# A change to a kernel

A Trainium2 kernel in raw Bass. Each change is traced through the code before it is run; then its result is given, and at the end why.

## The inputs

From the reference program:

~~~python
kernel_name = 'mk_lm_tower_d1_tok_ids256_r4_1782e4'
~~~

The reference program's inputs, by name, type and shape:

~~~text
x: int32 [64, 200]
L0_tok_item_emb: float32 [50001, 64]
L0_tok_pos_emb: float32 [200, 64]
L0_tok_ln0_w: float32 [64]
L0_tok_ln0_b: float32 [64]
L0_tok_cw: float32 [2, 101, 64, 2]
L0_tok_fln_w: float32 [2, 64]
L0_tok_fln_b: float32 [2, 64]
L0_tok_d1_w: float32 [2, 64, 256]
L0_tok_d1_b: float32 [2, 256]
L0_tok_d2_w: float32 [2, 256, 64]
L0_tok_d2_b: float32 [2, 64]
L0_tok_iln_w: float32 [2, 64]
L0_tok_iln_b: float32 [2, 64]
L0_attn_Wq: float32 [64, 512]
L0_attn_Wk: float32 [64, 512]
L0_attn_Wv: float32 [64, 512]
L0_attn_Wo: float32 [512, 64]
L0_ffn_Wr: float32 [64, 8]
L0_ffn_br: float32 [8]
L0_ffn_ln_g: float32 [8, 64]
L0_ffn_ln_b: float32 [8, 64]
L0_ffn_W1: float32 [8, 64, 256]
L0_ffn_b1: float32 [8, 256]
L0_ffn_W2: float32 [8, 256, 64]
L0_ffn_b2: float32 [8, 64]
~~~

## The kernel

This version passes the check below. Parts that the changes do not touch are left out, as marked.

~~~python
from contextlib import ExitStack
import concourse.bass as bass
from concourse import mybir
F32 = mybir.dt.float32
F16 = mybir.dt.float16
I32 = mybir.dt.int32
ALU = mybir.AluOpType
ACT = mybir.ActivationFunctionType
AX_X = mybir.AxisListType.X
RMAX = bass.bass_isa.ReduceOp.max
BATCH = 64
SEQ = 200
HID = 64
DFF = 256
HEADS = 8
EXPERTS = 8
EDIM = 256
LAYERS = 2
P = 128
S = SEQ // 2
TILES = 2 * BATCH
GT = 8
GROUPS = TILES // GT
# ... lines 24 to 29 stand in the diff
CSTEPS = HID // CH
EPS_TOK = 1e-12
EPS_LN = 1e-5
ds = bass.ds
# ... lines 34 to 38 left out
def first(g):
    return isinstance(g, int) and g == 0
# ... lines 41 to 61 left out
def build(nc, x, emb, pos, ln0_w, ln0_b, cw, fln_w, fln_b, d1_w, d1_b, d2_w, d2_b, iln_w, iln_b,
          wq, wk, wv, wo, wr, br, ln_g, ln_b, w1, b1, w2, b2, dft_re, dft_im, eye, selector, iota8,
          kern_dram, out):
    ctx = ExitStack()
    names = {}
    def sem(name):
        if name not in names:
            names[name] = ctx.enter_context(nc.semaphore(name))
        return names[name]
    def sb(stack, name, shape, dt=F32):
# ... lines 72 to 77 stand in the diff
        NHALF, PHALF = sb(ctx, "NHALF", [P, GT]), sb(ctx, "PHALF", [P, GT])
        EPS_T, EPS_L = sb(ctx, "EPS_T", [P, GT]), sb(ctx, "EPS_L", [P, GT])
        D1Z = sb(ctx, "D1Z", [P, LAYERS, 2, DFF])
# ... lines 81 to 92 stand in the diff
        W2S = sb(ctx, "W2S", [P, EXPERTS, 2, HID])
        B1S = sb(ctx, "B1S", [P, EXPERTS, 2])
        B2S = sb(ctx, "B2S", [P, EXPERTS])
        BR = sb(ctx, "BR", [S, EXPERTS])
        SEL = sb(ctx, "SEL", [P, EXPERTS, HID], F16)
        IOTA = sb(ctx, "IOTA", [S, EXPERTS])
        MX = sb(ctx, "MX", [P, 4])
        SC = sb(ctx, "SC", [P, 4])
        with ExitStack() as st:
# ... lines 102 to 107 left out
            GB = sb(st, "GB", [S, LAYERS, HID])
            CW0 = sb(st, "CW0", [S, LAYERS, HID, 2])
            KERN = sb(st, "KERN", [HID, LAYERS, LAGS])
            WX = sb(st, "WX", [HID, 3, HEADS * HID])
            WXT = sb(st, "WXT", [HID, 3, HEADS, 2, HID])
            WO = sb(st, "WO", [HID, HEADS, HID])
            AN = sb(st, "AN", [P, HEADS, HID])
            BN = sb(st, "BN", [P, HEADS, HID])
# ... lines 116 to 118 left out
            LB = sb(st, "LB", [HID, EXPERTS])
            WRN = sb(st, "WRN", [P, EXPERTS])
            MXP = sb(st, "MXP", [P, 4])
            INV = sb(st, "INV", [P, 4])
# ... lines 123 to 131 left out
            SS, RS, RT = (sb(st, f"n_{n}", [S, GT]) for n in ("SS", "RS", "RT"))
# ... lines 133 to 211 left out
            def _(pe):
# ... lines 213 to 228 left out
                for e in range(EXPERTS):
                    for c in range(2):
                        last = nc.tensor.matmul(B1P[:, e, c:c + 1], W1R[:, e, c * P:(c + 1) * P], LB[:, e:e + 1],
                                                start=True, stop=True)
                last.then_inc(sem("b1_done"), 1)
            @block.vector
# ... lines 235 to 258 stand in the diff
                nc.vector.tensor_copy(BN[:], BP_[:]).then_inc(sem("ab_copied"), 1)
                dve.wait_ge(sem("ab_copied"), 2)
                dve.wait_ge(sem("w1_scaled"), 1)
                flat = [AN[:].rearrange("p h d -> p (h d)"), BN[:].rearrange("p h d -> p (h d)"),
                        W1N[:].rearrange("p h d -> p (h d)"), WRN[:]]
# ... lines 264 to 287 stand in the diff
                    xv = xg.rearrange("s (b u) h -> s b u h", u=2)
                    nc.vector.tensor_tensor(xv, xv, POS[:].unsqueeze(1).broadcast_to([S, GT // 2, 2, HID]),
                                            ALU.add).then_inc(sem("pos_added"), 1)
# ... lines 291 to 295 left out
                def scale(g, b):
                    dve.wait_ge(sem("n_sq"), g + 1)
                    count = [NEWTON * g]
                    def link(ins):
                        ins.then_inc(sem("n_newton"), 1)
                        count[0] += 1
                        dve.wait_ge(sem("n_newton"), count[0])
# ... lines 303 to 305 left out
                    link(v.tensor_scalar(RS[:].bitcast(I32), SS[:].bitcast(I32), -0.5, float(0x5F3759DF), ALU.mult, ALU.add))
                    for _ in range(4):
                        link(v.tensor_tensor(RT[:], RS[:], RS[:], ALU.mult))
# ... lines 309 to 323 stand in the diff
                    YP = [pb(st, f"YP{l}_{i}", [S, CH, TILES]) for i in range(NT)]
                    block = st.enter_context(nc.Block())
# ... lines 326 to 361 left out
                with ExitStack() as st:
                    def two(name, shape, dt=F32):
                        return [sb(st, f"{name}{l}_{i}", shape, dt) for i in range(2)]
# ... lines 365 to 371 left out
                    PT = pb(st, f"f_PT{l}", [P, 512])
                    PH = [pb(st, f"f_PH{l}_{i}", [P, 512]) for i in range(4)]
                    PY = [pb(st, f"f_PY{l}_{i}", [P, 512]) for i in range(2)]
                    PR = pb(st, f"f_PR{l}", [S, GT, HID])
# ... lines 376 to 381 stand in the diff
                            nc.vector.reduce_sum(SUM[b][:, k, :], src, AX_X).then_inc(sem(f"f_sum{k}"), 1)
# ... lines 383 to 386 left out
                        def squares(k, g, b):
                            dve.wait_ge(sem(f"f_sq{k}"), gb + g + 1)
                            nc.vector.reduce_sum(SS[b][:, k, :], SQ[b][:, k], AX_X).then_inc(sem(f"f_ss{k}"), 1)
                        def scale(k, g, b, out_):
                            dve.wait_ge(sem(f"f_rs{k}"), gb + g + 1)
                            nc.vector.tensor_tensor(out_, CEN[b][:, k], RS[b][:, k, :].unsqueeze(2).broadcast_to([S, GT, HID]),
                                                    ALU.mult).then_inc(sem(f"f_norm{k}"), 1)
# ... lines 394 to 407 left out
                        def scale_out(g, b):
# ... lines 409 to 412 left out
                            scale(1, g, b, HB[b][:])
                            dve.wait_ge(sem("f_norm1"), gb + g + 1)
                            nc.vector.tensor_tensor(HB[b][:], HB[b][:], LASTW[:].unsqueeze(1).broadcast_to([S, GT, HID]),
# ... lines 416 to 423 stand in the diff
                    @block.scalar
                    def _(act):
                        def square(k, g, b):
                            act.wait_ge(sem(f"f_cen{k}"), gb + g + 1)
                            nc.scalar.activation(SQ[b][:, k], CEN[b][:, k], ACT.Square, scale=HID ** -0.5).then_inc(sem(f"f_sq{k}"), 1)
# ... lines 429 to 434 left out
                        def gelu(g, b):
                            if late(g):
                                act.wait_ge(sem("f_y"), gb + g - 1)
                            for i in range(4):
                                par, c = divmod(i, 2)
# ... lines 440 to 446 stand in the diff
                        def rstd(k, g, b):
                            pool.wait_ge(sem(f"f_ss{k}"), gb + g + 1)
                            nc.gpsimd.tensor_tensor(RS[b][:, k, :], SS[b][:, k, :], EPS_T[0:S, :], ALU.add).then_inc(sem(f"f_var{k}"), 1)
# ... lines 450 to 456 stand in the diff
                            pe.wait_ge(sem("f_norm0"), gb + g + 1)
                            if not first(g):
# ... lines 459 to 480 left out
                        def transpose_out(g, b):
                            pe.wait_ge(sem("f_r"), gb + g + 1)
                            if not first(g):
                                pe.wait_ge(sem("f_cen1"), gb + g)
                            for p in range(GT // 2):
# ... lines 486 to 492 stand in the diff
            SUM, SS, RS = two("a_SUM", [S, PT_]), two("a_SS", [S, PT_]), two("a_RS", [S, PT_])
# ... lines 494 to 504 stand in the diff
            block = st.enter_context(nc.Block())
            def exists(p):
# ... lines 507 to 512 stand in the diff
                    nc.vector.reduce_sum(SUM[b][:], tiles_of(p), AX_X).then_inc(sem("a_sum"), 1)
                    dve.wait_ge(sem("a_sum"), p + 1)
                    nc.vector.scalar_tensor_tensor(CEN[b][:], SUM[b][:].unsqueeze(2).broadcast_to([S, PT_, HID]),
                                                   -1.0 / HID, tiles_of(p), ALU.mult, ALU.add).then_inc(sem("a_cen"), 1)
                def squares(p, b):
                    dve.wait_ge(sem("a_sq"), p + 1)
                    nc.vector.reduce_sum(SS[b][:], SQ[b][:], AX_X).then_inc(sem("a_ss"), 1)
                def scale(p, b):
# ... lines 521 to 523 left out
                    nc.vector.tensor_tensor(XN[b][:], CEN[b][:].unsqueeze(2).broadcast_to([S, PT_, 2, HID]),
# ... lines 525 to 574 stand in the diff
                def rstd(p, b):
                    pool.wait_ge(sem("a_ss"), p + 1)
# ... lines 577 to 583 stand in the diff
                    act.wait_ge(sem("a_cen"), p + 1)
# ... lines 585 to 631 stand in the diff
                    last.then_inc(sem("a_xt"), 1)
                def values(p, b, i):
                    pe.wait_ge(sem("a_l2"), p + 1)
                    if not (isinstance(p, int) and p == 0 and i == 0):
                        pe.wait_ge(sem("a_u_sb"), p * PT_ + i)
# ... lines 637 to 661 stand in the diff
                                                    AT[h % 2][:, bb, jc * SEQ:(jc + 1) * SEQ],
                                                    start=(h == 0 and jc == 0), stop=(h == HEADS - 1 and jc == 1))
                    last.then_inc(sem("a_av"), 1)
                def transpose_out(p, b):
                    pe.wait_ge(sem("a_relu"), p + 1)
# ... lines 667 to 705 stand in the diff
            SUM, SS, RS, RV, VR = (two(f"m_{n}", [S, GT]) for n in ("SUM", "SS", "RS", "RV", "VR"))
            CEN, SQ, XN = two("m_CEN", [S, GT, HID]), two("m_SQ", [S, GT, HID]), two("m_XN", [S, GT, 2, HID])
            H2, L2 = two("m_H2", [P, 2, NC], F16), two("m_L2", [P, 2, NC], F16)
            LOG, EQ, OH1, OH2 = (sb(st, f"m_{n}", [S, GT, EXPERTS]) for n in ("LOG", "EQ", "OH1", "OH2"))
# ... lines 710 to 715 left out
            WT = two("m_WT", [P, 2, NC], F16)
# ... lines 717 to 719 left out
            ACC = two("m_ACC", [P, NC])
# ... lines 721 to 725 left out
            PY = pb(st, "m_PY", [P, 512])
            PW = pb(st, "m_PW", [P, 512])
# ... lines 728 to 730 left out
            def exists(g):
                return not isinstance(g, int) or 0 <= g < GROUPS
            @block.sync
            def _(sp):
                for g in range(GROUPS):
                    sp.wait_ge(sem("m_out"), g + 1)
# ... lines 737 to 743 stand in the diff
                nc.vector.memset(ZERO[:], 0.0).then_inc(sem("m_init"), 1)
                nc.vector.memset(ETILE[:], 2.718281828459045).then_inc(sem("m_init"), 1)
                nc.vector.tensor_copy(EYE16[:], EYE[0:S, 0:S]).then_inc(sem("m_init"), 1)
# ... lines 747 to 749 left out
                def centre(g, b):
                    nc.vector.reduce_sum(SUM[b][:], tiles_of(g), AX_X).then_inc(sem("m_sum"), 1)
                    dve.wait_ge(sem("m_sum"), g + 1)
                    nc.vector.scalar_tensor_tensor(CEN[b][:], SUM[b][:].unsqueeze(2).broadcast_to([S, GT, HID]),
                                                   -1.0 / HID, tiles_of(g), ALU.mult, ALU.add).then_inc(sem("m_cen"), 1)
                def squares(g, b):
                    dve.wait_ge(sem("m_sq"), g + 1)
                    nc.vector.reduce_sum(SS[b][:], SQ[b][:], AX_X).then_inc(sem("m_ss"), 1)
                def scale(g, b):
                    dve.wait_ge(sem("m_rs"), g + 1)
                    nc.vector.tensor_tensor(XN[b][:], CEN[b][:].unsqueeze(2).broadcast_to([S, GT, 2, HID]),
                                            RS[b][:].unsqueeze(2).unsqueeze(3).broadcast_to([S, GT, 2, HID]),
                                            ALU.mult).then_inc(sem("m_norm"), 1)
# ... lines 763 to 767 left out
                def route(g, b, part):
                    step = [NR * g + (0, 7, 13)[part]]
                    def link(ins):
                        ins.then_inc(sem("m_route"), 1)
                        step[0] = step[0] + 1
                        dve.wait_ge(sem("m_route"), step[0])
                    def bc(t):
                        return t[:].unsqueeze(2).broadcast_to([S, GT, EXPERTS])
# ... lines 776 to 788 left out
                    elif part == 1:
# ... lines 790 to 795 left out
                        v.tensor_tensor(DF[:], M2[:], M1[:], ALU.subtract).then_inc(sem("m_diff"), 1)
                    else:
                        dve.wait_ge(sem("m_exp"), g + 1)
# ... lines 799 to 813 stand in the diff
                    dve.wait_ge(sem("m_w"), n + 1)
                    nc.vector.tensor_copy(WBS[e % 2][:], PW[:, 0:NC]).then_inc(sem("m_wbs"), 1)
# ... lines 816 to 870 left out
                    def link(ins):
                        ins.then_inc(sem("m_stat"), 1)
                        step[0] = step[0] + 1
                        pool.wait_ge(sem("m_stat"), step[0])
# ... lines 875 to 882 left out
                    def link(ins):
                        ins.then_inc(sem("m_stat2"), 1)
                        step[0] = step[0] + 1
                        pool.wait_ge(sem("m_stat2"), step[0])
# ... lines 887 to 926 left out
                def square(g, b):
                    act.wait_ge(sem("m_cen"), g + 1)
                    nc.scalar.activation(SQ[b][:], CEN[b][:], ACT.Square, scale=HID ** -0.5).then_inc(sem("m_sq"), 1)
                def high(g, b):
                    act.wait_ge(sem("m_xt"), g + 1)
                    for i in range(2):
                        nc.scalar.copy(H2[b][:, i, :], PT[i][:, 0:NC]).then_inc(sem("m_h2"), 1)
# ... lines 934 to 1062 left out
    consts = {
        "dft_re": (fold * _np.cos(angle)).astype(_np.float32),
        "dft_im": (-fold * _np.sin(angle)).astype(_np.float32),
        "eye": _np.eye(P, dtype=_np.float32),
        "selector": sel,
        "iota8": (_np.arange(EXPERTS) - EXPERTS).astype(_np.float32),
# ... lines 1069 to 1079 left out
~~~

## The check

Each version is built for the chip and then run in the instruction-level simulator with its race detector on. The run must end, and the outputs must be finite and agree with the reference within bounds. A version can fail by a data race, a semaphore race, a deadlock, NaN or inf, wrong values, a read of memory that it has not written, or a refusal by the build. The simulator fills memory that was never written with NaN and refuses most reads of bytes that still belong to an earlier tile.

## Change 1, to the kernel above

~~~diff
--- before.py
+++ after.py
@@ -24,6 +24,7 @@
 NC = GT // 2 * S
 PT_ = 4
 PAIRS = BATCH // 2
+AHEAD = 2
 NBIN = SEQ // 2 + 1
 LAGS = SEQ + S
 CH = 4
@@ -72,6 +73,7 @@
         return stack.enter_context(nc.sbuf_tensor(name, shape, dt))
     def pb(stack, name, shape, dt=F32):
         return stack.enter_context(nc.psum_tensor(name, shape, dt))
+    zs = ExitStack()
     with ctx:
         X = sb(ctx, "X", [P, TILES, HID])
         EYE = sb(ctx, "EYE", [P, P])
@@ -81,12 +83,13 @@
         D2 = sb(ctx, "D2", [P, LAYERS, 2, HID])
         D1B = sb(ctx, "D1B", [P, LAYERS, 2])
         D2B = sb(ctx, "D2B", [P, LAYERS])
+        BSUM = sb(ctx, "BSUM", [P, HID])
         FW = sb(ctx, "FW", [P, LAYERS])
         FB = sb(ctx, "FB", [P, LAYERS])
         LASTW = sb(ctx, "LASTW", [S, HID])
         LASTB = sb(ctx, "LASTB", [S, HID])
         CBIAS = sb(ctx, "CBIAS", [S, LAYERS, HID])
-        AS = sb(ctx, "AS", [P, HEADS, P], F16)
+        AS = sb(ctx, "AS", [P, HEADS, HID], F16)
         BS = sb(ctx, "BS", [P, HEADS, HID], F16)
         W1S = sb(ctx, "W1S", [P, EXPERTS, EDIM], F16)
         WRS = sb(ctx, "WRS", [P, EXPERTS], F16)
@@ -235,24 +238,25 @@
             def _(dve):
                 nc.vector.memset(D1Z[:], 0.0).then_inc(sem("cleared"), 1)
                 for tile, value in ((NHALF, -0.5), (PHALF, 0.5), (EPS_T, EPS_TOK), (EPS_L, EPS_LN)):
-                    nc.vector.memset(tile[:], value).then_inc(sem("consts"), 1)
+                    nc.vector.memset(tile[:], value)
                 dve.wait_ge(sem("small_loads"), n_small)
+                count = [0]
+                def link(ins):
+                    ins.then_inc(sem("prepared"), 1)
+                    count[0] += 1
+                    dve.wait_ge(sem("prepared"), count[0])
                 for l in range(LAYERS):
                     dve.wait_ge(sem("kernel_summed"), l + 1)
-                    nc.vector.tensor_copy(KERN[:, l, :], KP[:, l, 0:LAGS]).then_inc(sem("k_a"), 1)
-                    dve.wait_ge(sem("k_a"), l + 1)
-                    nc.vector.tensor_scalar(KERN[:, l, S - 1:S], KERN[:, l, S - 1:S], 1.0, None,
-                                            ALU.add).then_inc(sem("k_b"), 1)
-                    dve.wait_ge(sem("k_b"), l + 1)
+                    link(nc.vector.tensor_copy(KERN[:, l, :], KP[:, l, 0:LAGS]))
+                    link(nc.vector.tensor_scalar(KERN[:, l, S - 1:S], KERN[:, l, S - 1:S], 1.0, None, ALU.add))
                     nc.vector.tensor_scalar(KERN[:, l, :], KERN[:, l, :], GAIN[:, l:l + 1], None,
                                             ALU.mult).then_inc(sem("kernel_ready"), 1)
-                    nc.vector.tensor_scalar(CBIAS[:, l, :], CW0[:, l, :, 0], 1.0, None, ALU.add).then_inc(sem("cb_a"), 1)
-                    dve.wait_ge(sem("cb_a"), l + 1)
-                    nc.vector.tensor_tensor(CBIAS[:, l, :], CBIAS[:, l, :], GB[:, l, :], ALU.mult).then_inc(sem("cb_b"), 1)
+                    link(nc.vector.tensor_scalar(CBIAS[:, l, :], CW0[:, l, :, 0], 1.0, None, ALU.add))
+                    nc.vector.tensor_tensor(CBIAS[:, l, :], CBIAS[:, l, :], GB[:, l, :], ALU.mult)
                 nc.vector.tensor_tensor(W1N[:], W1N[:], LG[:].unsqueeze(2).broadcast_to([P, EXPERTS, EDIM]),
                                         ALU.mult).then_inc(sem("w1_scaled"), 1)
                 dve.wait_ge(sem("b1_done"), 1)
-                nc.vector.tensor_tensor(B1S[:], B1S[:], B1P[:], ALU.add).then_inc(sem("b1_ready"), 1)
+                nc.vector.tensor_tensor(B1S[:], B1S[:], B1P[:], ALU.add)
                 dve.wait_ge(sem("a_done"), 1)
                 nc.vector.tensor_copy(AN[:], AP_[:]).then_inc(sem("ab_copied"), 1)
                 dve.wait_ge(sem("b_done"), 1)
@@ -264,24 +268,19 @@
                 for i, w in enumerate(flat):
                     nc.vector.reduce_max(MXP[:, i:i + 1], w, AX_X, apply_absolute_value=True).then_inc(sem("maxima"), 1)
                 dve.wait_ge(sem("max_all"), 1)
-                nc.vector.tensor_scalar(MX[:], MX[:], 1e-30, None, ALU.max).then_inc(sem("mx_guard"), 1)
-                dve.wait_ge(sem("mx_guard"), 1)
-                nc.vector.reciprocal(INV[:], MX[:]).then_inc(sem("mx_inv"), 1)
-                nc.vector.tensor_copy(SC[:], MX[:]).then_inc(sem("sc_a"), 1)
-                dve.wait_ge(sem("sc_a"), 1)
-                nc.vector.tensor_scalar(SC[:, 0:1], SC[:, 0:1], float(HID) ** 0.5, None, ALU.mult).then_inc(sem("sc_b"), 1)
-                dve.wait_ge(sem("mx_inv"), 1)
-                dst = [AS[:, :, 0:HID], BS[:], W1S[:], WRS[:]]
+                link(nc.vector.tensor_scalar(MX[:], MX[:], 1e-30, None, ALU.max))
+                nc.vector.tensor_copy(SC[:, 2:4], MX[:, 2:4])
+                nc.vector.tensor_scalar(SC[:, 0:1], MX[:, 0:1], 0.5 * float(HID) ** 0.5, None, ALU.mult)
+                nc.vector.tensor_scalar(SC[:, 1:2], MX[:, 1:2], 0.5, None, ALU.mult)
+                link(nc.vector.reciprocal(INV[:], MX[:]))
+                dst = [AS[:], BS[:], W1S[:], WRS[:]]
                 src = [AN[:], BN[:], W1N[:], WRN[:]]
                 for i in range(4):
-                    nc.vector.tensor_scalar(src[i], src[i], INV[:, i:i + 1], None, ALU.mult).then_inc(sem("normed"), 1)
-                    dve.wait_ge(sem("normed"), i + 1)
-                    nc.vector.tensor_copy(dst[i], src[i]).then_inc(sem("high"), 1)
-                    dve.wait_ge(sem("high"), i + 1)
-                    nc.vector.tensor_tensor(dst[i][HID:], src[i][HID:], dst[i][HID:], ALU.subtract).then_inc(sem("low"), 1)
-                dve.wait_ge(sem("low"), 4)
-                nc.vector.tensor_copy(AS[:, :, HID:], AS[:, :, 0:HID]).then_inc(sem("a_twice"), 1)
-                dve.wait_ge(sem("a_twice"), 1)
+                    link(nc.vector.tensor_scalar(src[i], src[i], INV[:, i:i + 1], None, ALU.mult))
+                    link(nc.vector.tensor_copy(dst[i], src[i]))
+                    nc.vector.tensor_tensor(dst[i][HID:], src[i][HID:], dst[i][HID:], ALU.subtract)
+                link(nc.vector.reduce_sum(BSUM[:], BN[:].rearrange("p h d -> p d h"), AX_X))
+                nc.vector.tensor_scalar(BSUM[:], BSUM[:], 0.5, None, ALU.mult)
                 def centre(g, b):
                     dve.wait_ge(sem(f"gathered{g}"), 16 * GT)
                     xg = X[0:S, g * GT:(g + 1) * GT, :]
@@ -309,15 +308,15 @@
                         link(v.scalar_tensor_tensor(RT[:], RT[:], -0.5, SS[:], ALU.mult, ALU.mult))
                         link(v.scalar_tensor_tensor(RS[:], RT[:], 1.5, RS[:], ALU.add, ALU.mult))
                     v.tensor_tensor(X[0:S, g * GT:(g + 1) * GT, :], CEN[b][:],
-                                    RS[:].unsqueeze(2).broadcast_to([S, GT, HID]), ALU.mult).then_inc(sem("n_out"), 1)
+                                    RS[:].unsqueeze(2).broadcast_to([S, GT, HID]), ALU.mult)
                 for g in range(GROUPS + 1):
                     if g < GROUPS:
                         centre(g, g % 2)
                     if g > 0:
                         scale(g - 1, (g - 1) % 2)
+        Z = sb(zs, "Z", [P, TILES, HID])
         for l in range(LAYERS):
             with ExitStack() as lay:
-                Z = sb(lay, f"Z{l}", [P, TILES, HID])
                 with ExitStack() as st:
                     NT = 4
                     T = [sb(st, f"T{l}_{i}", [S, CH, SEQ]) for i in range(NT)]
@@ -376,6 +375,7 @@
                     block = st.enter_context(nc.Block())
                     gb = l * GROUPS
                     last_layer = l == LAYERS - 1
+                    count = AHEAD if last_layer else GROUPS
                     @block.vector
                     def _(dve):
                         def centre(k, src, g, b):
@@ -416,8 +416,8 @@
                                                     ALU.mult).then_inc(sem("f_lastw"), 1)
                             dve.wait_ge(sem("f_lastw"), g + 1)
                             nc.vector.tensor_tensor(xg, HB[b][:], LASTB[:].unsqueeze(1).broadcast_to([S, GT, HID]),
-                                                    ALU.add).then_inc(sem("f_lastb"), 1)
-                        pipelined(dve, GROUPS, 2, [
+                                                    ALU.add)
+                        pipelined(dve, count, 2, [
                             (lambda g, b: centre(0, Z[0:S, ds(g * GT, GT), :], g, b), 0), (scale_in, 1), (residual, 2),
                             (lambda g, b: squares(0, g, b), 0), (centre_out, 2), (scale_out, 3),
                             (lambda g, b: squares(1, g, b), 2)])
@@ -440,7 +440,7 @@
                                 act.wait_ge(sem("f_h"), 4 * (gb + g) + i + 1)
                                 nc.scalar.activation(G[b][:, par, c, :], PH[i][:, 0:NC], ACT.Gelu,
                                                      bias=D1B[:, l, c:c + 1]).then_inc(sem("f_gelu"), 1)
-                        pipelined(act, GROUPS, 2, [(lambda g, b: square(0, g, b), 0), (affine, 1),
+                        pipelined(act, count, 2, [(lambda g, b: square(0, g, b), 0), (affine, 1),
                                                    (gelu, 1), (lambda g, b: square(1, g, b), 2)])
                     @block.gpsimd
                     def _(pool):
@@ -450,7 +450,7 @@
                             pool.wait_ge(sem(f"f_var{k}"), gb + g + 1)
                             nc.gpsimd.tensor_tensor(RS[b][:, k, :], RS[b][:, k, :], NHALF[0:S, 0:GT],
                                                     ALU.pow).then_inc(sem(f"f_rs{k}"), 1)
-                        pipelined(pool, GROUPS, 2, [(lambda g, b: rstd(0, g, b), 0), (lambda g, b: rstd(1, g, b), 2)])
+                        pipelined(pool, count, 2, [(lambda g, b: rstd(0, g, b), 0), (lambda g, b: rstd(1, g, b), 2)])
                     @block.tensor
                     def _(pe):
                         def transpose_in(g, b):
@@ -486,7 +486,7 @@
                                 last = nc.tensor.transpose(PR[:, 2 * p:2 * p + 2, :], R[b][:, p * S:(p + 1) * S],
                                                            EYE[:])
                             last.then_inc(sem("f_rt"), 1)
-                        pipelined(pe, GROUPS, 2, [(transpose_in, 1), (transpose_out, 2), (up, 1), (down, 1)])
+                        pipelined(pe, count, 2, [(transpose_in, 1), (transpose_out, 2), (up, 1), (down, 1)])
         with ExitStack() as st:
             def two(name, shape, dt=F32):
                 return [sb(st, f"{name}_{i}", shape, dt) for i in range(2)]
@@ -494,11 +494,21 @@
             CEN, SQ, XN = two("a_CEN", [S, PT_, HID]), two("a_SQ", [S, PT_, HID]), two("a_XN", [S, PT_, 2, HID])
             H2, L2 = two("a_H2", [P, NC], F16), two("a_L2", [P, NC], F16)
             U = two("a_U", [S, PT_, HEADS, HID])
-            TS = two("a_TS", [P, NC], F16)
+            TS = two("a_TS", [P, 2, NC], F16)
             AT = two("a_AT", [S, 2, NC])
             RO = two("a_RO", [P, SEQ])
-            PT = pb(st, "a_PT", [P, 512])
+            XS = two("a_XS", [P, 2])
+            CB = two("a_CB", [P, 1])
             PU = pb(st, "a_PU", [P, 512])
+            PT = PU
+            fSUM, fSS, fRS = (sb(st, f"x_{n}", [S, 2, GT]) for n in ("SUM", "SS", "RS"))
+            fCEN, fSQ = (sb(st, f"x_{n}", [S, 2, GT, HID]) for n in ("CEN", "SQ"))
+            fXN, fHB = (sb(st, f"x_{n}", [S, GT, HID]) for n in ("XN", "HB"))
+            fXT, fR = (sb(st, f"x_{n}", [P, NC]) for n in ("XT", "R"))
+            fG = sb(st, "x_G", [P, 4, NC])
+            PF = pb(st, "x_PF", [P, 512])
+            PFR = PF[0:S, :].rearrange("s (t h) -> s t h", h=HID)
+            L1 = LAYERS - 1
             PTT = pb(st, "a_PTT", [P, 512])
             PO = pb(st, "a_PO", [P, 512])
             PS = [pb(st, f"a_PS{i}", [P, 2, 512]) for i in range(2)]
@@ -507,6 +517,15 @@
                 return not isinstance(p, int) or 0 <= p < PAIRS
             def tiles_of(p):
                 return X[0:S, ds(p * PT_, PT_), :]
+            def grouped(eng, begin, main):
+                begin()
+                main(0)
+                with eng.Fori(1, GROUPS - AHEAD) as g:
+                    main(g)
+                for g in range(GROUPS - AHEAD, GROUPS):
+                    main(g)
+            def fed(g):
+                return not isinstance(g, int) or g + AHEAD < GROUPS
             @block.vector
             def _(dve):
                 def centre(p, b):
@@ -525,50 +544,98 @@
                                             RS[b][:].unsqueeze(2).unsqueeze(3).broadcast_to([S, PT_, 2, HID]),
                                             ALU.mult).then_inc(sem("a_norm"), 1)
                 def low(p, b):
-                    dve.wait_ge(sem("a_h2"), p + 1)
+                    dve.wait_ge(sem("a_h2"), 2 * p + 2)
                     nc.vector.tensor_tensor(L2[b][:], PT[:, 0:NC], H2[b][:], ALU.subtract).then_inc(sem("a_l2"), 1)
                 def values(p, b, i):
                     dve.wait_ge(sem("a_u"), p * PT_ + i + 1)
                     nc.vector.tensor_copy(U[b][:, i, :, :].rearrange("s h d -> s (h d)"),
                                           PU[0:S, :]).then_inc(sem("a_u_sb"), 1)
-                def query_low(n, k):
+                def query_low(n, h):
+                    own, other = slice((h % 2) * HID, (h % 2 + 1) * HID), slice((1 - h % 2) * HID, (2 - h % 2) * HID)
+                    ts = TS[h // 2 % 2]
                     dve.wait_ge(sem("a_tcast"), n + 1)
-                    nc.vector.tensor_tensor(TS[k][HID:, :], PTT[HID:, 0:NC], TS[k][HID:, :],
+                    nc.vector.tensor_tensor(ts[other, h % 2, :], PTT[own, 0:NC], ts[own, h % 2, :],
                                             ALU.subtract).then_inc(sem("a_tlow"), 1)
+                def feed_forward(g, k):
+                    v = nc.vector
+                    zg = Z[0:S, ds((g + AHEAD) * GT, GT), :]
+                    xg = X[0:S, ds((g + AHEAD) * GT, GT), :]
+                    def wide(t):
+                        return t.unsqueeze(2).broadcast_to([S, GT, HID])
+                    if k in (0, 10):
+                        i = k // 10
+                        src = (zg, PFR)[i]
+                        if i:
+                            dve.wait_ge(sem("x_rt"), g + 1)
+                        v.reduce_sum(fSUM[:, i, :], src, AX_X).then_inc(sem(f"x_sum{i}"), 1)
+                        dve.wait_ge(sem(f"x_sum{i}"), g + 1)
+                        v.scalar_tensor_tensor(fCEN[:, i], wide(fSUM[:, i, :]), -1.0 / HID, src, ALU.mult,
+                                               ALU.add).then_inc(sem(f"x_cen{i}"), 1)
+                    if k in (1, 11):
+                        i = k // 10
+                        dve.wait_ge(sem(f"x_sq{i}"), g + 1)
+                        v.reduce_sum(fSS[:, i, :], fSQ[:, i], AX_X).then_inc(sem(f"x_ss{i}"), 1)
+                    if k in (3, 13):
+                        i = k // 10
+                        dve.wait_ge(sem(f"x_rs{i}"), g + 1)
+                        v.tensor_tensor((fXN, fHB)[i][:], fCEN[:, i], wide(fRS[:, i, :]), ALU.mult).then_inc(sem(f"x_norm{i}"), 1)
+                    if k == 9:
+                        dve.wait_ge(sem("x_y"), g + 1)
+                        v.scalar_tensor_tensor(fR[:], PF[:, 0:NC], D2B[:, L1:L1 + 1], fXT[:], ALU.add,
+                                               ALU.add).then_inc(sem("x_r"), 1)
+                    if k == 14:
+                        dve.wait_ge(sem("x_norm1"), g + 1)
+                        v.tensor_tensor(fHB[:], fHB[:], LASTW[:].unsqueeze(1).broadcast_to([S, GT, HID]),
+                                        ALU.mult).then_inc(sem("x_w"), 1)
+                    if k == 15:
+                        dve.wait_ge(sem("x_w"), g + 1)
+                        v.tensor_tensor(xg, fHB[:], LASTB[:].unsqueeze(1).broadcast_to([S, GT, HID]),
+                                        ALU.add).then_inc(sem("x_b"), 1)
+                def constant(p, b):
+                    dve.wait_ge(sem("a_c"), p + 1)
+                    nc.vector.tensor_scalar(CB[b][:], PU[:, 2 * P:2 * P + 1], SC[:, 1:2], None, ALU.mult).then_inc(sem("a_cb"), 1)
                 def add(p):
                     dve.wait_ge(sem("a_ot"), p + 1)
                     xv = tiles_of(p).rearrange("s (b u) d -> s u b d", u=2)
                     nc.vector.tensor_tensor(xv, xv, PU[0:S, 0:2 * P].rearrange("s (u b d) -> s u b d", u=2, b=2),
                                             ALU.add).then_inc(sem("a_added"), 1)
-                def begin(p, b):
-                    if first(p):
-                        centre(0, 0)
-                        squares(0, 0)
-                        scale(0, 0)
-                        low(0, 0)
-                        for i in range(PT_):
-                            values(0, 0, i)
-                        query_low(0, 0)
-                def main(p, b):
-                    nxt, nb = p + 1, 1 - b
-                    for h in range(HEADS):
-                        n = p * HEADS + h
-                        if h < HEADS - 1 or exists(nxt):
-                            query_low(n + 1, (h + 1) % 2)
-                        if h == 2 and exists(p - 1):
-                            add(p - 1)
-                        if exists(nxt):
-                            if h == 0:
-                                centre(nxt, nb)
-                            if h == 1:
-                                squares(nxt, nb)
+                def begin():
+                    centre(0, 0)
+                    squares(0, 0)
+                    scale(0, 0)
+                    low(0, 0)
+                    for i in range(PT_):
+                        values(0, 0, i)
+                    query_low(0, 0)
+                    query_low(1, 1)
+                def main(g):
+                    for b in range(2):
+                        p = 2 * g + b
+                        nxt, nb = p + 1, 1 - b
+                        for h in range(HEADS):
+                            n = p * HEADS + h
+                            if h < HEADS - 2 or exists(nxt):
+                                query_low(n + 2, (h + 2) % HEADS)
                             if h == 2:
-                                scale(nxt, nb)
-                            if h == 4:
-                                low(nxt, nb)
-                            if h >= 4:
-                                values(nxt, nb, h - 4)
-                pipelined(dve, PAIRS, 2, [(begin, 0), (main, 1)])
+                                constant(p, b)
+                            if h == 2 and exists(p - 1):
+                                add(p - 1)
+                            if exists(nxt):
+                                if h == 0:
+                                    if b and not first(g):
+                                        dve.wait_ge(sem("x_b"), g)
+                                    centre(nxt, nb)
+                                if h == 1:
+                                    squares(nxt, nb)
+                                if h == 2:
+                                    scale(nxt, nb)
+                                if h == 4:
+                                    low(nxt, nb)
+                                if h >= 4:
+                                    values(nxt, nb, h - 4)
+                            if fed(g):
+                                feed_forward(g, b * HEADS + h)
+                grouped(dve, begin, main)
                 add(PAIRS - 1)
             @block.gpsimd
             def _(pool):
@@ -577,7 +644,18 @@
                     nc.gpsimd.tensor_tensor(RS[b][:], SS[b][:], EPS_L[0:S, 0:PT_], ALU.add).then_inc(sem("a_var"), 1)
                     pool.wait_ge(sem("a_var"), p + 1)
                     nc.gpsimd.tensor_tensor(RS[b][:], RS[b][:], NHALF[0:S, 0:PT_], ALU.pow).then_inc(sem("a_rs"), 1)
-                pipelined(pool, PAIRS, 2, [(rstd, 0)])
+                def feed_forward(g, i):
+                    pool.wait_ge(sem(f"x_ss{i}"), g + 1)
+                    nc.gpsimd.tensor_tensor(fRS[:, i, :], fSS[:, i, :], EPS_T[0:S, :], ALU.add).then_inc(sem(f"x_var{i}"), 1)
+                    pool.wait_ge(sem(f"x_var{i}"), g + 1)
+                    nc.gpsimd.tensor_tensor(fRS[:, i, :], fRS[:, i, :], NHALF[0:S, :], ALU.pow).then_inc(sem(f"x_rs{i}"), 1)
+                def main(g):
+                    for b in range(2):
+                        if exists(2 * g + b + 1):
+                            rstd(2 * g + b + 1, 1 - b)
+                        if fed(g):
+                            feed_forward(g, b)
+                grouped(pool, lambda: rstd(0, 0), main)
             @block.scalar
             def _(act):
                 def square(p, b):
@@ -585,47 +663,73 @@
                     nc.scalar.activation(SQ[b][:], CEN[b][:], ACT.Square, scale=HID ** -0.5).then_inc(sem("a_sq"), 1)
                 def high(p, b):
                     act.wait_ge(sem("a_xt"), p + 1)
-                    nc.scalar.copy(H2[b][:], PT[:, 0:NC]).then_inc(sem("a_h2"), 1)
-                def query_high(n, k):
-                    act.wait_ge(sem("a_t"), n + 1)
-                    nc.scalar.copy(TS[k][:], PTT[:, 0:NC]).then_inc(sem("a_tcast"), 1)
-                def sigmoid(n, k):
+                    for bb in range(2):
+                        cols = slice(bb * SEQ, (bb + 1) * SEQ)
+                        nc.scalar.activation(H2[b][:, cols], PT[:, cols], ACT.Identity,
+                                             accum_out=XS[b][:, bb:bb + 1]).then_inc(sem("a_h2"), 1)
+                def query_high(pair, h):
+                    own = slice((h % 2) * HID, (h % 2 + 1) * HID)
+                    act.wait_ge(sem("a_t"), pair + 1)
+                    nc.scalar.copy(TS[h // 2 % 2][own, h % 2, :], PTT[own, 0:NC]).then_inc(sem("a_tcast"), 1)
+                def feed_forward(g, k):
+                    if k in (0, 10):
+                        i = k // 10
+                        act.wait_ge(sem(f"x_cen{i}"), g + 1)
+                        nc.scalar.activation(fSQ[:, i], fCEN[:, i], ACT.Square, scale=HID ** -0.5).then_inc(sem(f"x_sq{i}"), 1)
+                    if k == 4:
+                        act.wait_ge(sem("x_xt"), g + 1)
+                        nc.scalar.activation(fXT[:], PF[:, 0:NC], ACT.Identity, bias=FB[:, L1:L1 + 1],
+                                             scale=FW[:, L1:L1 + 1]).then_inc(sem("x_xt_sb"), 1)
+                    if 5 <= k <= 8:
+                        i = k - 5
+                        act.wait_ge(sem("x_h"), 4 * g + i + 1)
+                        nc.scalar.activation(fG[:, i, :], PF[:, 0:NC], ACT.Gelu,
+                                             bias=D1B[:, L1, i % 2:i % 2 + 1]).then_inc(sem("x_g"), 1)
+                def tanh(n, k):
                     act.wait_ge(sem("a_s"), n + 1)
                     if late(n):
                         act.wait_ge(sem("a_av"), n - 1)
-                    nc.scalar.activation(AT[k][:], PS[k][0:S, :, 0:NC], ACT.Sigmoid,
-                                         scale=SC[0:S, 0:1]).then_inc(sem("a_sig"), 1)
+                    nc.scalar.activation(AT[k][:], PS[k][0:S, :, 0:NC], ACT.Tanh,
+                                         scale=SC[0:S, 0:1]).then_inc(sem("a_tanh"), 1)
                 def relu(p, b):
                     act.wait_ge(sem("a_av"), (p + 1) * HEADS)
                     if late(p):
                         act.wait_ge(sem("a_ot"), p - 1)
-                    nc.scalar.activation(RO[b][:], PO[:, 0:SEQ], ACT.Relu, scale=SC[:, 1:2]).then_inc(sem("a_relu"), 1)
-                def begin(p, b):
-                    if first(p):
-                        square(0, 0)
-                        high(0, 0)
-                        query_high(0, 0)
-                def main(p, b):
-                    nxt, nb = p + 1, 1 - b
-                    for h in range(HEADS):
-                        n = p * HEADS + h
-                        if h < HEADS - 1 or exists(nxt):
-                            query_high(n + 1, (h + 1) % 2)
-                        if h == 4 and exists(nxt):
-                            high(nxt, nb)
-                        sigmoid(n, h % 2)
-                        if h == 0 and exists(p - 1):
-                            relu(p - 1, nb)
-                        if exists(nxt) and h == 0:
-                            square(nxt, nb)
-                pipelined(act, PAIRS, 2, [(begin, 0), (main, 1)])
+                    act.wait_ge(sem("a_cb"), p + 1)
+                    nc.scalar.activation(RO[b][:], PO[:, 0:SEQ], ACT.Relu, bias=CB[b][:], scale=SC[:, 1:2]).then_inc(sem("a_relu"), 1)
+                def begin():
+                    square(0, 0)
+                    high(0, 0)
+                    query_high(0, 0)
+                    query_high(0, 1)
+                def main(g):
+                    for b in range(2):
+                        p = 2 * g + b
+                        nxt, nb = p + 1, 1 - b
+                        for h in range(HEADS):
+                            n = p * HEADS + h
+                            k = b * HEADS + h
+                            if h < HEADS - 2 or exists(nxt):
+                                query_high(p * (HEADS // 2) + h // 2 + 1, (h + 2) % HEADS)
+                            if h == 4 and exists(nxt):
+                                high(nxt, nb)
+                            if fed(g) and 4 <= k <= 8:
+                                feed_forward(g, k)
+                            tanh(n, h % 2)
+                            if h == 0 and exists(p - 1):
+                                relu(p - 1, nb)
+                            if h == 0 and exists(nxt):
+                                square(nxt, nb)
+                            if fed(g) and k in (0, 10):
+                                feed_forward(g, k)
+                grouped(act, begin, main)
                 relu(PAIRS - 1, (PAIRS - 1) % 2)
             @block.tensor
             def _(pe):
                 def transpose_in(p, b):
                     pe.wait_ge(sem("a_norm"), p + 1)
                     if not first(p):
-                        pe.wait_ge(sem("a_l2"), p)
+                        pe.wait_ge(sem("a_u_sb"), p * PT_)
                     for i in range(PT_):
                         last = nc.tensor.transpose(PT[:, i * S:(i + 1) * S],
                                                    XN[b][:, i, :, :], EYE[0:S, 0:S])
@@ -637,25 +741,61 @@
                     cols = slice(i * S, (i + 1) * S)
                     nc.tensor.matmul(PU[0:S, :], H2[b][:, cols], BS[:], start=True, stop=False)
                     nc.tensor.matmul(PU[0:S, :], L2[b][:, cols], BS[:], start=False, stop=True).then_inc(sem("a_u"), 1)
-                def query(n, b, h):
-                    if not first(n):
-                        pe.wait_ge(sem("a_tlow"), n)
-                    nc.tensor.matmul(PTT[:, 0:NC], AS[:, h, :], H2[b][:], start=True, stop=False)
-                    nc.tensor.matmul(PTT[:, 0:NC], AS[:, h, :], L2[b][:], start=False, stop=True).then_inc(sem("a_t"), 1)
+                def query(pair, b, h):
+                    if not first(pair):
+                        pe.wait_ge(sem("a_tlow"), 2 * pair)
+                    w = AS[:, h:h + 2, :]
+                    nc.tensor.matmul(PTT[:, 0:NC], w, H2[b][:], start=True, stop=False)
+                    nc.tensor.matmul(PTT[:, 0:NC], w, L2[b][:], start=False, stop=True).then_inc(sem("a_t"), 1)
+                def feed_forward(g, k):
+                    if k == 3:
+                        pe.wait_ge(sem("x_norm0"), g + 1)
+                        if not first(g):
+                            pe.wait_ge(sem("x_cen1"), g)
+                        for p in range(GT // 2):
+                            last = nc.tensor.transpose(PF[:, p * S:(p + 1) * S], fXN[:, 2 * p:2 * p + 2, :], EYE[0:S, 0:S])
+                        last.then_inc(sem("x_xt"), 1)
+                    if 4 <= k <= 7:
+                        i = k - 4
+                        if i == 0:
+                            pe.wait_ge(sem("x_xt_sb"), g + 1)
+                        else:
+                            pe.wait_ge(sem("x_g"), 4 * g + i)
+                        nc.tensor.matmul(PF[:, 0:NC], D1Z[:, L1, i // 2, i % 2 * P:(i % 2 + 1) * P], fXT[:],
+                                         start=True, stop=True).then_inc(sem("x_h"), 1)
+                    if k == 8:
+                        pe.wait_ge(sem("x_g"), 4 * g + 4)
+                        for c in range(2):
+                            for par in range(2):
+                                last = nc.tensor.matmul(PF[par * HID:(par + 1) * HID, 0:NC], D2[:, L1, c, :],
+                                                        fG[:, 2 * par + c, :], start=(c == 0), stop=(c == 1))
+                        last.then_inc(sem("x_y"), 1)
+                    if k == 9:
+                        pe.wait_ge(sem("x_r"), g + 1)
+                        for p in range(GT // 2):
+                            last = nc.tensor.transpose(PFR[:, 2 * p:2 * p + 2, :], fR[:, p * S:(p + 1) * S], EYE[:])
+                        last.then_inc(sem("x_rt"), 1)
                 def scores(n, b, h):
                     pe.wait_ge(sem("a_tlow"), n + 1)
                     if late(n):
-                        pe.wait_ge(sem("a_sig"), n - 1)
+                        pe.wait_ge(sem("a_tanh"), n - 1)
                     for bb in range(2):
                         for jc in range(2):
                             cols = slice((2 * bb + jc) * S, (2 * bb + jc + 1) * S)
                             o = PS[h % 2][0:S, bb, jc * SEQ:(jc + 1) * SEQ]
-                            q = TS[h % 2][:, bb * SEQ:(bb + 1) * SEQ]
+                            q = TS[h // 2 % 2][:, h % 2, bb * SEQ:(bb + 1) * SEQ]
                             nc.tensor.matmul(o, H2[b][:, cols], q, start=True, stop=False)
                             last = nc.tensor.matmul(o, L2[b][:, cols], q, start=False, stop=True)
                     last.then_inc(sem("a_s"), 1)
+                def constant(p, b):
+                    if first(p):
+                        pe.wait_ge(sem("a_u_sb"), PT_)
+                    for bb in range(2):
+                        last = nc.tensor.matmul(PU[bb * HID:(bb + 1) * HID, 2 * P:2 * P + 1], BSUM[:], XS[b][:, bb:bb + 1],
+                                                start=True, stop=True)
+                    last.then_inc(sem("a_c"), 1)
                 def mix(n, b, h):
-                    pe.wait_ge(sem("a_sig"), n + 1)
+                    pe.wait_ge(sem("a_tanh"), n + 1)
                     for jc in range(2):
                         for bb in range(2):
                             last = nc.tensor.matmul(PO[bb * HID:(bb + 1) * HID, 0:SEQ], U[b][:, 2 * bb + jc, h, :],
@@ -667,39 +807,48 @@
                     for u in range(2):
                         last = nc.tensor.transpose(PU[0:S, u * P:(u + 1) * P], RO[b][:, u * S:(u + 1) * S], EYE[:])
                     last.then_inc(sem("a_ot"), 1)
-                def begin(p, b):
-                    if first(p):
-                        transpose_in(0, 0)
-                        for i in range(PT_):
-                            values(0, 0, i)
-                        query(0, 0, 0)
-                def main(p, b):
-                    nxt, nb = p + 1, 1 - b
-                    for h in range(HEADS):
-                        n = p * HEADS + h
-                        if h < HEADS - 1:
-                            query(n + 1, b, h + 1)
-                        elif exists(nxt):
-                            query(n + 1, nb, 0)
-                        scores(n, b, h)
-                        if h > 0:
+                def begin():
+                    transpose_in(0, 0)
+                    for i in range(PT_):
+                        values(0, 0, i)
+                    query(0, 0, 0)
+                def main(g):
+                    for b in range(2):
+                        p = 2 * g + b
+                        nxt, nb = p + 1, 1 - b
+                        for h in range(HEADS):
+                            n = p * HEADS + h
+                            if h % 2 == 0:
+                                pair = p * (HEADS // 2) + h // 2 + 1
+                                if h < HEADS - 2:
+                                    query(pair, b, h + 2)
+                                elif exists(nxt):
+                                    query(pair, nb, 0)
+                            scores(n, b, h)
+                            if h > 0:
+                                if h == 1 and exists(p - 1):
+                                    pe.wait_ge(sem("a_relu"), p)
+                                mix(n - 1, b, h - 1)
+                            elif exists(p - 1):
+                                mix(n - 1, nb, HEADS - 1)
                             if h == 1 and exists(p - 1):
-                                pe.wait_ge(sem("a_relu"), p)
-                            mix(n - 1, b, h - 1)
-                        elif exists(p - 1):
-                            mix(n - 1, nb, HEADS - 1)
-                        if h == 1 and exists(p - 1):
-                            transpose_out(p - 1, nb)
-                        if exists(nxt):
-                            if h == 3:
-                                transpose_in(nxt, nb)
-                            if h == 4 and exists(p - 1):
-                                pe.wait_ge(sem("a_added"), p)
-                            if h >= 4:
-                                values(nxt, nb, h - 4)
-                pipelined(pe, PAIRS, 2, [(begin, 0), (main, 1)])
+                                transpose_out(p - 1, nb)
+                            if h == 1:
+                                constant(p, b)
+                            if exists(nxt):
+                                if h == 3:
+                                    pe.wait_ge(sem("a_cb"), p + 1)
+                                    if exists(p - 1):
+                                        pe.wait_ge(sem("a_added"), p)
+                                    transpose_in(nxt, nb)
+                                if h >= 4:
+                                    values(nxt, nb, h - 4)
+                            if fed(g):
+                                feed_forward(g, b * HEADS + h)
+                grouped(pe, begin, main)
                 mix(PAIRS * HEADS - 1, (PAIRS - 1) % 2, HEADS - 1)
                 transpose_out(PAIRS - 1, (PAIRS - 1) % 2)
+        zs.close()
         with ExitStack() as st:
             def two(name, shape, dt=F32):
                 return [sb(st, f"{name}_{i}", shape, dt) for i in range(2)]
@@ -737,7 +886,7 @@
                     sp.dma_start(out_v[:, g * GT:(g + 1) * GT, :], OUT[g % 2][:]).then_inc(sem(f"m_stored{g % 2}"), 16)
                 for b in range(2):
                     sp.wait_ge(sem(f"m_stored{b}"), 16 * (GROUPS // 2))
-            NR = 17
+            NR = 20
             @block.vector
             def _(dve):
                 nc.vector.memset(WP[:], 0.0).then_inc(sem("m_init"), 1)
@@ -799,15 +948,12 @@
                         link(v.tensor_scalar(WA[:], EX[:], 1.0, None, ALU.add))
                         link(v.reciprocal(WA[:], WA[:]))
                         link(v.tensor_tensor(WB_[:], EX[:], WA[:], ALU.mult))
-                        v.tensor_tensor(OH1[:], OH1[:], bc(WA), ALU.mult).then_inc(sem("m_oh1"), 1)
+                        link(v.tensor_tensor(OH1[:], OH1[:], bc(WA), ALU.mult))
                         link(v.tensor_tensor(OH2[:], OH2[:], bc(WB_), ALU.mult))
-                        dve.wait_ge(sem("m_oh1"), g + 1)
-                        v.tensor_tensor(WG[:], OH1[:], OH2[:], ALU.add).then_inc(sem("m_wg"), 1)
-                        dve.wait_ge(sem("m_wg"), g + 1)
+                        link(v.tensor_tensor(WG[:], OH1[:], OH2[:], ALU.add))
                         if not first(g):
                             dve.wait_ge(sem("m_wt_ps"), g)
-                        v.tensor_copy(WP[:, :, 0:EXPERTS], WG[:]).then_inc(sem("m_wphigh"), 1)
-                        dve.wait_ge(sem("m_wphigh"), g + 1)
+                        link(v.tensor_copy(WP[:, :, 0:EXPERTS], WG[:]))
                         v.tensor_tensor(WP[:, :, HID:HID + EXPERTS], WG[:], WP[:, :, 0:EXPERTS],
                                         ALU.subtract).then_inc(sem("m_wp"), 1)
                 def weigh(n, e):
~~~

### Trace

1. The diff in order. `AHEAD = 2` is new. `zs` becomes a second stack and one `Z` replaces `Z0`/`Z1`. `BSUM` is added and `AS` shrinks to [P, 8, 64]. In the first block, increments such as `consts`, `cb_b`, `b1_ready` and `n_out` go, and a `prepared` chain appears. `SC` now carries factors of 0.5. The layer loops run `count` groups, 2 in the last layer. The attention block gets `TS` [P, 2, NC], `XS`, `CB`, `PT = PU`, the `x_*` buffers and `PF`. There, queries go in head pairs, Sigmoid becomes Tanh plus a constant, and the remaining feed-forward groups are interleaved. `zs.close()` follows. `NR` goes from 17 to 20 with routing on one chain.

2. Preparation. Does `BSUM` read finished data? The linked normalisation of `BN` precedes the linked `reduce_sum`, and the scaling by 0.5 waits on that link. `SC` reads `MX` after its link, and `INV` is linked before use. The memsets lose only their increments; no printed line waits on `consts`, `n_out`, `f_lastb` or `b1_ready`. Some lines of this block are left out.

3. Arithmetic. sigmoid(x) = 0.5 + 0.5 tanh(x/2). `SC[:, 0:1]` has the inner half and `SC[:, 1:2]` the outer half. The constant is the sum of U over tokens and heads. `XS` holds token sums, and the high/low layout implies that partitions 0:64 and 64:128 of `XS` and `BN` repeat, so contracting 128 rows counts twice and the 0.5 in `BSUM` corrects it. The values agree.

4. Space. PSUM in attention: PU, PF, PTT, PO are 4 banks and each `PS` is 2 banks, giving 8 of 8. SBUF adds Z at 32 KiB and roughly 22 KiB of `x_*` buffers beside X at 32 KiB and U at 16 KiB, well under the usable size.

5. Head pairs. `w = AS[:, h:h + 2, :]` is 128 columns, so head h lands in PTT rows 0:64 and h+1 in 64:128. `query_high` writes `own`, and `query_low` writes `other` from PTT[own] and ts[own]. For odd h the high part lies in rows 64:128, and H2/L2 repeat across halves, so the contraction agrees. ACT on rows 64:128 and DVE on rows 0:64 of PTT are in different quadrants, which the Trainium skill's PSUM page allows together. `query(pair)` waits `a_tlow` 2*pair, so pair 1 waits for 2: both heads are read.

6. Is TS overwritten early? Head n+2 reuses the slot of head n-2. ACT has passed tanh(n-1), which waited `a_s` >= n, so scores(n-2) is complete. That closes it.

7. Deadlock at p=0, h=0: PE query(1) needs a_tlow 2, given by DVE's `begin`. DVE query_low(2) needs a_tcast 3, from ACT query_high(1, 2), which needs a_t 2. At p=1, h=1 PE needs a_relu 1; ACT relu(0) needs a_av 8 from PE's h=0 and a_cb 1 from p=0, h=2. All advance. At h=3, a_cb p+1 comes from DVE's h=2, fed by PE's constant at h=1.

8. Feed-forward. k=0 centres group g+2. PE transposes at 3, ACT affine at 4, four matmul/Gelu pairs share PF through `x_h`/`x_g`, then down at 8, `x_r` at 9, transpose at 9, centre at 10, output at 15. Next g: PE waits `x_cen1` >= g before PF. Attention centres group g+1 at b=1 after `x_b` >= g, written by trip g-1. At g=14 the wait is 14 and trips 0..13 gave 14. Closed.

9. PU and U. The copy of U is now issued at a different place relative to query_low. DVE order at pair p-1, h=7: query_low(8p+1), taking a_tlow to 8p+2, and then values(p, 3), which copies PU into U[b][:, 3] and takes a_u_sb to 4p+4. Query_low(8p+2) comes later, at h=0 of p.

10. Who on PE waits for that last copy when p >= 1? Take p=1. PE's values(1, 0, 3) waits a_u_sb 7, so copies 0..2 are covered. Then h=0: query(5) waits a_tlow 10, met by query_low(9), which is issued before the copy of tile 3. scores(8) waits a_tlow 9 and a_tanh 7. mix(7) waits a_tanh 8. At h=1: scores(9) waits a_tlow 10 and a_tanh 8; then `a_relu` 1; then mix(8) waits a_tanh 9 and reads `U[b][:, 2 * bb + jc, h, :]`, tile 3 included.

11. Does ACT carry the order? a_tanh 9 is tanh(8), which waits a_s 9 and a_av 7. Before it come query_high(5, 2), waiting a_t 6 from query(5). relu(0) waits a_av 8 and a_cb 1, and DVE's constant(0) ran at h=2 of pair 0, before the copy. square(2) waits a_cen 3, which does follow the copy, but it is issued after relu(0) and increments nothing awaited here. The FF gelu at k=8 waits only x_h 4 from PE. So a_u_sb 8 is implied by none of these.

12. In the old order query_low ran one head ahead: query(10) at h=1 waited a_tlow 10, and query_low(9) was issued after values(1, 3). Running two heads ahead moves that increment before the copy, and the implied edge is gone.

13. The same gap touches PU. `transpose_out(0)` at h=1 has only a_relu 1, then writes PU[0:100, 0:256], which DVE's copy of tile 3 reads. `constant(1)` then writes PU column 256; its a_u_sb wait stands under `if first(p)`, hence only for p=0. PE writing a bank DVE still reads is also the collision the PSUM page warns of. The copy would usually finish during the score matmuls, but no semaphore says so.

14. Neighbours. transpose_in(nxt) into PU at h=3 waits a_u_sb p*4+4, a_cb and a_added: closed, though later than step 13. XS for pair p is read after a_l2 has covered a_h2. PO is guarded by a_relu.

15. Routing: part 2 starts at 13 and has seven links, ending at 20 = `NR`, where four gave 17. This agrees. `zs.close()` comes after the attention block that last reads Z.

16. Weighing: the build, space, values and progress look sound. The first fault is at p=1, h=1: mix(8) reading U tile 3, and transpose_out(0) writing PU, both unordered with the DVE copy. It holds on every pair after the first. The likely timing is benign, so the failure is forecast as a report by the race detector, not as wrong values.

Verdict before the run: it fails with a data race (chance of passing: 22 in 100).

### Result

The version failed with a data race.

~~~text
RaceCondition: Single-core race (core 0)
READ(a_U_1) without proper synchronization with prior op WRITE(a_U_1) which is DVE instruction #577, but this READ is only synchronized with DVE instructions through #576.
Prior Instruction I-2613 : DVE TensorCopy wait:S[a_u]>=8 out=[dt.float32@a_U_1_set+1536:[[2048, 100], [1, 512]]] in=[dt.float32@a_PU_set:[[512, 100], [1, 512]]]  update:S[a_u_sb]++1
Current Instruction I-3821 :  PE Matmult out=[dt.float32@a_PO_set+32768:[[512, 64], [1, 200]]] in=[dt.float32@a_AT_0_set+600:[[800, 100], [1, 200]], dt.float32@a_U_1_set+1536:[[2048, 100], [1, 64]]] start_tensor_calc=False stop_tensor_calc=False tile_size=(128, 64) tile_position=(0, 64)  update:S[a_av]++1
~~~

## Trying a fix

Steps 9 to 12 found it. DVE #577, waiting `a_u` >= 8, copies into `a_U_1` at 1536, tile 3; I-3821 reads that from `AT_0` at 600 in `mix(8)`. PE must wait for `a_u_sb` before `mix`; that place also covers step 13's `transpose_out`.

~~~diff
--- before.py
+++ after.py
@@ -828,4 +828,5 @@
                             if h > 0:
                                 if h == 1 and exists(p - 1):
+                                    pe.wait_ge(sem("a_u_sb"), (p + 1) * PT_)
                                     pe.wait_ge(sem("a_relu"), p)
                                 mix(n - 1, b, h - 1)
~~~

At p = 1 the wait is for 8, the count that DVE's copy of tile 3 gives in pair 0, so `mix(8)` and `transpose_out(0)` follow it. Pair 0 is covered by `a_tlow`. The copy needs only `values`, issued earlier on PE, so no cycle forms, and later increments follow the wait. The remaining risk is a second fault hidden behind this race, perhaps in the interleaved feed-forward or the left-out routing lines. Chance of passing: 87 in 100.

The patched version passed the check.

The pass confirms the missing order. It was not run on a chip. The patch cures the fault: the wait makes `mix(8)` and `transpose_out(0)` follow DVE's copy, and gives up their overlap with it. The forecast's "The copy needs only `values`" is false: DVE first issues query_low(9), which waits `a_tcast` 10 from ACT. No cycle follows, since PE issued that cast's query earlier. In the try, "reads that from `AT_0` at 600" is also wrong: I-3821 reads the copied bytes from `a_U_1` at 1536, and `AT_0` at 600 is its other operand. For the check, no other printed place needs mending.

## Why change 1 failed

The deciding rule comes from the message and the code: an access must be ordered, here by a semaphore wait or a chain of them, after the other engine's write to the same bytes, and a write likewise after the other engine's read. Before the change, `scores(9)` protected both `U` and `PU`, because the increment it awaited was issued after the copy. The Trainium skill's overview calls unsynchronised concurrent access a real hazard, so a chip is exposed. Harm there was not measured, and timing may hide it.

The trace in hindsight. Steps 10 to 13 decided it. Step 10 has one slip: PE issues `values(1, 1, 3)` there, not `values(1, 0, 3)`, since `nb` is 1 at p = 0. The count of 7 does not depend on it, and the argument of these steps holds. The message confirms the pair of accesses that step 10 names.

The second fault, in step 13, was `transpose_out(0)` and then `constant(1)` writing `PU` while DVE may still read it. The message does not report it. The patched version does not have it, since the added wait stands before both on the PE queue.

The pass also settles the deadlock, feed-forward and `NR` checks of steps 7, 8 and 15 for the simulator. Step 2 rested partly on left-out lines.

To carry over. When a software pipeline is made to run further ahead, list each buffer that relied on the moved increment of another stage. Check in the producer's queue whether that increment now comes before the last write or read that it used to follow, here the last `a_u_sb` copy, and whether another wait still gives the order.
